# A change to a kernel

A Trainium2 kernel in raw Bass. Each change is traced through the code before it is run; then its result is given, and at the end why.

## The inputs

The reference program's inputs, by name, type and shape:

~~~text
L0_attn_x: float32 [2, 4096, 512]
L0_attn_time_maa_x: float32 [512]
L0_attn_time_maa: float32 [4, 1, 1, 512]
L0_attn_maa_w1: float32 [128, 512]
L0_attn_maa_w2: float32 [4, 32, 512]
L0_attn_decay_w1: float32 [64, 512]
L0_attn_decay_w2: float32 [64, 512]
L0_attn_aaa_w1: float32 [16, 512]
L0_attn_aaa_w2: float32 [16, 512]
L0_attn_kkk_w1: float32 [16, 512]
L0_attn_kkk_w2: float32 [16, 512]
L0_attn_gate_w1: float32 [128, 512]
L0_attn_gate_w2: float32 [128, 512]
L0_attn_ma_w1: float32 [16, 512]
L0_attn_ma_w2: float32 [16, 512]
L0_attn_mk_w1: float32 [16, 512]
L0_attn_mk_w2: float32 [16, 512]
L0_attn_time_decay: float32 [512]
L0_attn_time_faaaa: float32 [512]
L0_attn_time_aaaaa: float32 [512]
L0_attn_time_misc_a: float32 [512]
L0_attn_time_misc_k: float32 [512]
L0_attn_Wr: float32 [512, 512]
L0_attn_Wk: float32 [512, 512]
L0_attn_Wv: float32 [512, 512]
L0_attn_Wo: float32 [512, 512]
L0_attn_ln_w: float32 [512]
L0_attn_ln_b: float32 [512]
L0_ffn_weight_q: int8 [512, 512]
L0_ffn_weight_scale: float32 [512]
L0_ffn_bias: float32 [512]
~~~

## The kernel

This version passes the check below. Parts that the changes do not touch are left out, as marked.

~~~python
from contextlib import ExitStack
import concourse.bass as bass
from concourse import mybir
F32 = mybir.dt.float32
BF16 = mybir.dt.bfloat16
I32 = mybir.dt.int32
ALU = mybir.AluOpType
ACT = mybir.ActivationFunctionType
AX = mybir.AxisListType
P = 128
HS = 32
CHUNK = 32
HALF = CHUNK // 2
TB = 64
DECAY_SCALE = -0.6065306597126334
LN_EPS = 1e-5
GN_EPS = 64e-5
KK_FLOOR = 1e-24
SIG_FLOOR = 2.0 ** -60
SS_SCALE = 2.0 ** 20
LN_SS_SCALE = 20 * 0.6931471805599453
Q_EPS = 1e-6
ROUND = 1.5 * 2.0 ** 23
ONE_ROW = 96
def count(i, per_tile, k):
    return i * per_tile + k
def rwkv_ffn_kernel(nc, a, out):
    B, T, C = a["x"].shape
    KB = C // P
    QH = P // HS
    NC = TB // CHUNK
    G = KB * B * NC
    GS = KB * B
    TOK = B * TB
    W = KB * TOK
    NT = T // TB
    assert TOK == P and W == 512 and C % P == 0
    with ExitStack() as ctx:
        def sb(name, shape, dt=F32):
            return ctx.enter_context(nc.sbuf_tensor(name, shape, dt))
        def sem(name):
            return ctx.enter_context(nc.semaphore(name))
# ... lines 43 to 51 left out
        DEC, AAA, MA, KKK, MK = range(5)
# ... lines 53 to 77 left out
        mix = sb("mix", [P, KB, B, TB])
        lo = sb("lo", [P, TOK])
        XWA, XK, XV, XRG = range(4)
# ... lines 81 to 130 left out
        banks = [ctx.enter_context(nc.psum_tensor(f"bank{n}", [P, 512], F32)) for n in range(8)]
        fb, ob, rb = banks[:3], banks[3], banks[4:]
        MIX_BANK = (2, 0, 2, 2)
# ... lines 134 to 178 left out
        LIN = 64
        assert R1 <= LIN and LIN + 2 * R2 <= ONE_ROW
        RG = a["maa_w2"].shape[1]
# ... lines 182 to 197 left out
        ALL_LOADED = 16 * (len(plain_loads) + len(padded_loads))
        N_ZEROED = 4
        block = ctx.enter_context(nc.Block())
        GH, SH = G // 2, GS // 2
        U_AT = SH * 3 * CHUNK
        def quad(h):
            return slice(HS * h, HS * h + HS)
        def half(h):
            return slice(GH * h, GH * h + GH)
        def step_half(h):
            return slice(SH * h, SH * h + SH)
        def pairs(bank):
            return bank[:].rearrange("p (g j t) -> p g j t", j=2, t=CHUNK)
        def singles(bank, n=0):
            return bank[:, n * GH * HS:(n + 1) * GH * HS].rearrange("p (g t) -> p g t", t=HS)
        RHS, OUT, NEW = range(3)
        def step_bank(c, h):
            return rb[2 + h] if c == 0 else rb[h]
        def step_part(bank, part):
            return bank[:, 0:U_AT].rearrange("p (g j t) -> p g j t", j=3, t=CHUNK)[:, :, part, :]
        def solutions(bank):
            return bank[:, U_AT:].rearrange("p (g t) -> p g t", t=HS)
        def step(c, h):
            return 2 * c + h + 1
        STEPS = 2 * NC
        @block.sync
        def _(sp):
            def load_x(i):
                sp.wait_ge(v_xn, count(i, 1, 0))
                for b in range(B):
                    sp.dma_start(xin[b * TB:(b + 1) * TB, :], x_tiles[i, b]).then_inc(x_loaded, 16)
# ... lines 229 to 234 left out
            def store(m):
                sp.wait_ge(g_out, count(m, 1, 1))
                for b in range(B):
                    sp.dma_start(out_tiles[m, b], o_sb[b * TB:(b + 1) * TB, :]).then_inc(stored, 16)
# ... lines 239 to 259 left out
        def _(pool):
            steps = [0]
            def then(ins):
                steps[0] += 1
                ins.then_inc(pool_const, 1)
                pool.wait_ge(pool_const, steps[0])
# ... lines 266 to 279 left out
            def keep(t, base, per_row, per_col, compare=ALU.is_ge, fill=0.0):
                then(pool.affine_select(out=t, in_=t, compare_op=compare, fill=fill, base=base,
                                        pattern=[[per_col, t.shape[1]]], channel_multiplier=per_row))
# ... lines 283 to 298 left out
            def mul(out_, in0, in1):
                return nc.gpsimd.tensor_tensor(out_, in0, in1, ALU.mult)
            def add(out_, in0, in1):
                return nc.gpsimd.tensor_tensor(out_, in0, in1, ALU.add)
            def norm_rstd(i):
                pool.wait_ge(v_st1, count(i, 3, 3))
                nc.gpsimd.tensor_tensor(rs1[:, 1:2], rs1[:, 0:1], minus_half[:], ALU.pow).then_inc(g_rs1, 1)
            def mixed_inputs(i, first, last):
                for n in range(first, last + 1):
                    pool.wait_ge(v_xm, count(i, 4, n + 1))
                    add(xm[n][:], xm[n][:], xT[:, :, :, 1:]).then_inc(g_xm, 1)
# ... lines 310 to 328 left out
            def cross_part(m, h):
                g = half(h)
                mul(et[:, g], mt[:, g], mask_cross_T[:].unsqueeze(1).to_broadcast([P, GH, CHUNK])).then_inc(g_et, 1)
# ... lines 332 to 337 left out
            def bonus(m):
                pool.wait_ge(v_q, count(m, 1, 1))
                mul(qk, aq[:, :, 1, :], kt[:]).then_inc(g_qk, 1)
# ... lines 341 to 345 left out
            def add_bonus(n):
                pool.wait_ge(v_z2, count(n, 1, 1))
                add(yc[:], yc[:], rkv[:]).then_inc(g_z3, 1)
            def norm2_rstd(n):
                pool.wait_ge(v_st2, count(n, 3, 3))
                nc.gpsimd.tensor_tensor(rs2[:, 1:2], rs2[:, 0:1], minus_half[:], ALU.pow).then_inc(g_rs2, 1)
                add(x2b[:], xres[:], ffn_bias[:]).then_inc(g_x2b, 1)
            def finish_rows(n):
                pool.wait_ge(g_x2b, count(n, 1, 1))
                pool.wait_ge(v_ffn, count(n, 1, 1))
                add(o_sb[:], o_sb[:], x2b[:]).then_inc(g_out, 1)
            def tile_step(i, mix=True, project=True, solve=True, finish=True):
# ... lines 358 to 376 left out
                if mix:
                    mixed_inputs(j, XWA, XK)
                if solve:
                    for h in range(2):
# ... lines 381 to 383 left out
                if mix:
                    mixed_inputs(j, XV, XRG)
                if finish:
                    finish_rows(n)
# ... lines 388 to 398 left out
        def _(act):
            def run(out_, in_, func, **kw):
                return nc.scalar.activation(out_, in_, func, **kw)
            def front_transposed(i):
                act.wait_ge(g_xm, count(i, 4, 0))
                act.wait_ge(v_mix, count(i, 1, 0))
                run(xT[:, :, :, 0:1], xT[:, :, :, TB:TB + 1], ACT.Copy).then_inc(a_carry, 1)
                act.wait_ge(a_carry, count(i, 1, 1))
                act.wait_ge(p_xT, count(i, 1, 1))
                run(xT[:, :, :, 1:], fb[0][:].rearrange("p (k b t) -> p k b t", k=KB, b=B),
                    ACT.Copy).then_inc(a_xT, 1)
            def low_rank(i):
                act.wait_ge(p_lo, count(i, 1, 1))
                run(lo[:], fb[1][:, 0:TOK], ACT.Tanh).then_inc(a_lo, 1)
            def hidden(i, n):
                act.wait_ge(p_hid, count(i, 2, n + 1))
                bank = fb[n]
                run(hid[n][0:LIN, :], bank[0:LIN, 0:TOK], ACT.Tanh)
                run(hid[n][LIN:, :], bank[LIN:, 0:TOK], ACT.Identity, bias=one_row[LIN:, :]).then_inc(a_hid, 1)
            def gate_hidden(i):
                act.wait_ge(p_hg, count(i, 1, 1))
                run(hid[2][:], fb[1][:, 0:TOK], ACT.Tanh).then_inc(a_hg, 1)
# ... lines 421 to 424 left out
            def decay_gate(i):
                act.wait_ge(p_z, count(i, 1, 1))
                run(z[:], fb[2][:], ACT.Copy).then_inc(a_z, 1)
                run(sig[:], fb[2][:], ACT.Sigmoid).then_inc(a_sig, 1)
            def squares(i):
                act.wait_ge(v_kk, count(i, 1, 1))
                run(sq[:], kk[:], ACT.Square).then_inc(a_sq, 1)
# ... lines 432 to 435 left out
            def ma_gate(i):
                act.wait_ge(p_ma, count(i, 1, 1))
                run(gma[:], fb[1][:], ACT.Sigmoid).then_inc(a_ma, 1)
            def mk_gate(i):
                act.wait_ge(p_mk, count(i, 1, 1))
                run(gmk[:], fb[0][:], ACT.Sigmoid).then_inc(a_mk, 1)
# ... lines 442 to 446 left out
            def exponentials(i):
                act.wait_ge(a_lnss, count(i, 1, 1))
                run(rn[:], rn[:], ACT.Exp, scale=-0.5, bias=ss_shift[:]).then_inc(a_rn, 1)
                act.wait_ge(v_cum, count(i, 1, 1))
                run(pinv[:], cum[:], ACT.Exp, scale=-DECAY_SCALE).then_inc(a_pinv, 1)
                cum_c = cum[:].rearrange("p (g t) -> p g t", t=CHUNK)
                act.wait_ge(v_pl, count(i, 1, 0))
                run(pdec[:, :, 1:], cum_c, ACT.Exp, scale=DECAY_SCALE).then_inc(a_p, 1)
            def key_decay(i):
                act.wait_ge(v_wm, count(i, 1, 1))
                run(z[:], z[:], ACT.Exp).then_inc(a_ew, 1)
            def queries(i):
                act.wait_ge(p_r, count(i, 1, 1))
                act.wait_ge(v_q, count(i, 1, 0))
                run(r_raw, fb[1][:].rearrange("p (g t) -> p g t", t=CHUNK), ACT.Copy).then_inc(a_r, 1)
            def values(i):
                act.wait_ge(p_v, count(i, 1, 1))
                act.wait_ge(v_kept, count(i, 1, 0))
                run(val[:], fb[2][:], ACT.Copy).then_inc(a_v, 1)
            def power(m, h, ready, done):
                act.wait_ge(ready, count(m, 2, h + 1))
                run(pw[:, half(h), 0, :], pairs(rb[h])[:, :, 0, :], ACT.Copy).then_inc(done, 1)
            def power1(m, h):
                act.wait_ge(p_p1, count(m, 2, h + 1))
                run(pw[:, half(h), 0, :], singles(rb[h]), ACT.Copy).then_inc(a_p1, 1)
            def cross(m, h):
                act.wait_ge(p_et, count(m, 2, h + 1))
                run(mt[:, half(h)], singles(rb[h], 1), ACT.Copy).then_inc(a_et, 1)
            def solution(m, c, h):
                act.wait_ge(p_u, count(m, STEPS, step(c, h)))
                run(u_sb[:, step_half(h)], solutions(step_bank(c, h)), ACT.Copy).then_inc(a_u, 1)
            def outputs(m, c, h):
                act.wait_ge(v_snew, count(m, STEPS, step(c, h)))
                act.wait_ge(p_yc, count(m, 1, 0))
                run(y_sb[:].rearrange("p (g c t) -> p g c t", c=NC, t=CHUNK)[:, step_half(h), c, :],
                    step_part(step_bank(c, h), OUT), ACT.Copy).then_inc(a_y, 1)
            def output_gate(m):
                act.wait_ge(p_g, count(m, 1, 1))
                act.wait_ge(v_yg, count(m, 1, 0))
                run(gate[:], fb[0][:], ACT.Copy).then_inc(a_g, 1)
            def centred(n):
                act.wait_ge(p_yc, count(n, 1, 1))
                run(ysq[:], ob[:], ACT.Square).then_inc(a_ysq, 1)
                run(yc[:], ob[:], ACT.Copy).then_inc(a_yc, 1)
            def log_variance(n):
                act.wait_ge(p_var, count(n, 1, 1))
                run(gn_rstd[:], ob[:], ACT.Ln, bias=gn_eps[:]).then_inc(a_lnv, 1)
            def inverse_deviation(n):
                act.wait_ge(a_lnv, count(n, 1, 1))
                run(gn_rstd[:], gn_rstd[:], ACT.Exp, scale=-0.5).then_inc(a_rstd, 1)
            def quantised(n):
                act.wait_ge(p_qT, count(n, 1, 1))
                run(qT[:], ob[:].bitcast(BF16)[:, 0:W].rearrange("p (k t) -> p k t", k=KB),
                    ACT.Copy).then_inc(a_qT, 1)
            def tile_step(i, mix=True, project=True, solve=True, finish=True):
                j, m, n = i + 1, i - 1, i - 2
                if finish:
                    centred(n)
                if project:
                    keys(i)
                    squares(i)
                    decay_gate(i)
                    a_gate(i)
                if solve:
                    power1(m, 0)
                if project:
                    ma_gate(i)
                if solve:
                    power1(m, 1)
                if project:
                    mk_gate(i)
                if solve:
                    power(m, 0, p_p2, a_p2)
                    power(m, 1, p_p2, a_p2)
                    power(m, 0, p_p3, a_p3)
                if finish:
                    log_variance(n)
                if project:
                    logarithms(i)
                if solve:
                    power(m, 1, p_p3, a_p3)
                if finish:
                    inverse_deviation(n)
                if project:
                    queries(i)
                    exponentials(i)
                    key_decay(i)
                if solve:
                    cross(m, 0)
                    cross(m, 1)
                if project:
                    values(i)
                if mix:
                    front_transposed(j)
                    low_rank(j)
                if solve:
                    for h in range(2):
                        solution(m, 0, h)
                    output_gate(m)
                    for h in range(2):
                        outputs(m, 0, h)
                if project:
                    gate_hidden(i)
                if solve:
                    for h in range(2):
                        solution(m, 1, h)
                    for h in range(2):
                        outputs(m, 1, h)
                if mix:
                    for h in range(2):
                        hidden(j, h)
                if finish:
                    quantised(n)
            act.wait_ge(loaded, ALL_LOADED)
            act.wait_ge(const_done, 2)
            tile_step(-1, project=False, solve=False, finish=False)
            tile_step(0, solve=False, finish=False)
            tile_step(1, finish=False)
            with act.Fori(2, NT - 1) as i:
                tile_step(i)
            tile_step(NT - 1, mix=False)
            tile_step(NT, mix=False, project=False)
            tile_step(NT + 1, mix=False, project=False, solve=False)
        @block.vector
        def _(dve):
            V = nc.vector
            def tt(out_, in0, in1, op):
                return V.tensor_tensor(out_, in0, in1, op)
            def by_chunk(t):
                return t[:].rearrange("p (g t) -> p g t", t=CHUNK)
            def norm_input(i):
                dve.wait_ge(x_loaded, count(i, 32, 32))
                V.bn_stats(bn1[:], xin[:]).then_inc(v_st1, 1)
                dve.wait_ge(v_st1, count(i, 3, 1))
                V.memset(rs1[:], 0.0)
                V.bn_aggr(mv1[:], bn1[:]).then_inc(v_st1, 1)
                dve.wait_ge(v_st1, count(i, 3, 2))
                V.tensor_scalar(rs1[:, 0:1], mv1[:, 1:2], LN_EPS, None, ALU.add).then_inc(v_st1, 1)
            def normalised(i):
                dve.wait_ge(g_rs1, count(i, 1, 1))
                dve.wait_ge(p_xT, count(i, 1, 0))
                V.tensor_scalar(xn[:], xin[:], mv1[:, 0:1], rs1[:, 1:2], ALU.subtract,
                                ALU.mult).then_inc(v_xn, 1)
            def shift_mix(i):
                dve.wait_ge(a_xT, count(i, 1, 1))
                tt(xx[:], xT[:, :, :, 0:TB], xT[:, :, :, 1:], ALU.subtract).then_inc(v_xx, 1)
                dve.wait_ge(v_xx, count(i, 1, 1))
                for k in range(KB):
                    ins = V.scalar_tensor_tensor(mix[:, k], xx[:, k], maa_x[:, k:k + 1], xT[:, k, :, 1:],
                                                 ALU.mult, ALU.add)
                ins.then_inc(v_mix, 1)
            def mixed_inputs(i, first, last):
                for n in range(first, last + 1):
                    dve.wait_ge(p_xm, count(i, 4, n + 1))
                    g = (1, 2, 3, 0)[n]
                    bank = fb[MIX_BANK[n]]
                    for k in range(KB):
                        ins = V.scalar_tensor_tensor(
                            xm[n][:, k], bank[:, k * TOK:(k + 1) * TOK].rearrange("p (b t) -> p b t", b=B),
                            maa[:, g, k:k + 1], xx[:, k], ALU.add, ALU.mult)
                    ins.then_inc(v_xm, 1)
            def removal_keys(i):
                dve.wait_ge(p_kkk, count(i, 1, 1))
                dve.wait_ge(a_k, count(i, 1, 1))
                tt(kk[:], fb[1][:], kraw[:], ALU.add).then_inc(v_kk, 1)
            def decay_sums(i):
                dve.wait_ge(a_sig, count(i, 1, 1))
                V.tensor_scalar(lnsig[:], sig[:], SIG_FLOOR, None, ALU.max).then_inc(v_sigc, 1)
                V.tensor_tensor_scan(cum[:], chunk_reset[:], sig[:], 0.0, ALU.mult, ALU.add).then_inc(v_cum, 1)
            def key_norm(i):
                dve.wait_ge(p_ss, count(i, 1, 1))
                V.tensor_scalar(rn[:], fb[2][:], KK_FLOOR, None, ALU.max).then_inc(v_ss, 1)
# ... lines 619 to 622 left out
            def key_decay(i):
                dve.wait_ge(a_lnsig, count(i, 1, 1))
                tt(z[:], z[:], lnsig[:], ALU.min).then_inc(v_w, 1)
                dve.wait_ge(v_w, count(i, 1, 1))
                dve.wait_ge(a_mk, count(i, 1, 1))
                V.scalar_tensor_tensor(z[:], z[:], -0.5, gmk[:], ALU.add, ALU.mult).then_inc(v_wm, 1)
            def removal_directions(i):
                dve.wait_ge(a_rn, count(i, 1, 1))
                dve.wait_ge(v_kk, count(i, 1, 1))
                tt(kk[:], kk[:], rn[:], ALU.mult).then_inc(v_kkn, 1)
# ... lines 633 to 644 left out
            def enter(m):
                dve.wait_ge(a_p, count(m, 1, 1))
                V.tensor_copy(plast[:].unsqueeze(2), pdec[:, :, CHUNK:]).then_inc(v_pl, 1)
# ... lines 648 to 661 left out
            def scores_b(m, h):
                dve.wait_ge(p_sb, count(m, 2, h + 1))
                V.transpose(mt[:, half(h)], pairs(rb[h])[:, :, 0, :]).then_inc(v_mt, 1)
                masked(pm[:, half(h), 0:2, :], rb[h], mask_b).then_inc(v_pm, 1)
            def scores_k(m, h):
                dve.wait_ge(p_sk, count(m, 2, h + 1))
                masked(km[:, half(h), 0:2, :], rb[2 + h], mask_k).then_inc(v_km, 1)
            def transpose_power(m, h, ready, done):
                dve.wait_ge(ready, count(m, 2, h + 1))
                V.transpose(pt[:, half(h)], pw[:, half(h), 0, :]).then_inc(done, 1)
            def add_power(m, h, done):
                tt(pw[:, half(h), 1, :], pairs(rb[h])[:, :, 1, :], pw[:, half(h), 1, :], ALU.add).then_inc(done, 1)
            def half_inverse(m, h):
                dve.wait_ge(p_t3, count(m, 2, h + 1))
                tt(pw[:, half(h), 1, :], singles(rb[h]), pw[:, half(h), 1, :], ALU.add).then_inc(v_t3, 1)
                dve.wait_ge(v_t3, count(m, 2, h + 1))
                V.transpose(pt[:, half(h)], pw[:, half(h), 1, :]).then_inc(v_t3T, 1)
            def inverse(m, h):
                dve.wait_ge(p_t, count(m, 2, h + 1))
                tt(pw[:, half(h), 1, :], singles(rb[h]), pw[:, half(h), 1, :], ALU.add).then_inc(v_t, 1)
            def right_hand_sides(m, c, h):
                dve.wait_ge(p_rhs, count(m, STEPS, step(c, h)))
                V.transpose(rhs_sb[:, step_half(h)], step_part(step_bank(c, h), RHS)).then_inc(v_rhs, 1)
# ... lines 685 to 691 left out
            def bonus(m):
                dve.wait_ge(p_rk, count(m, 1, 1))
                dve.wait_ge(g_z3, count(m, 1, 0))
                tt(by_chunk(rkv), by_chunk(fb[1]), val_kept, ALU.mult).then_inc(v_rkv, 1)
            def head_norm(n):
                dve.wait_ge(a_rstd, count(n, 1, 1))
                tt(yc[:], yc[:], gn_rstd[:], ALU.mult).then_inc(v_z1, 1)
                dve.wait_ge(v_z1, count(n, 1, 1))
                for k in range(KB):
                    c = slice(k * TOK, (k + 1) * TOK)
                    ins = V.tensor_scalar(yc[:, c], yc[:, c], ln_w[:, k:k + 1], ln_b[:, k:k + 1], ALU.mult,
                                          ALU.add)
                ins.then_inc(v_z2, 1)
            def gate_heads(n):
                dve.wait_ge(g_z3, count(n, 1, 1))
                dve.wait_ge(a_g, count(n, 1, 1))
                tt(yc[:], yc[:], gate[:], ALU.mult).then_inc(v_yg, 1)
            def residual(n):
                dve.wait_ge(p_o, count(n, 1, 1))
                dve.wait_ge(res_loaded, count(n, 32, 32))
                tt(xres[:], ob[:], xres[:], ALU.add).then_inc(v_x2, 1)
                dve.wait_ge(v_x2, count(n, 1, 1))
                V.bn_stats(bn2[:], xres[:]).then_inc(v_st2, 1)
                dve.wait_ge(v_st2, count(n, 3, 1))
                V.memset(rs2[:], 0.0)
                V.bn_aggr(mv2[:], bn2[:]).then_inc(v_st2, 1)
                dve.wait_ge(v_st2, count(n, 3, 2))
                V.tensor_scalar(rs2[:, 0:1], mv2[:, 1:2], LN_EPS, None, ALU.add).then_inc(v_st2, 1)
            def quantise(n):
                dve.wait_ge(g_rs2, count(n, 1, 1))
                V.tensor_scalar(x2n[:], xres[:], mv2[:, 0:1], rs2[:, 1:2], ALU.subtract, ALU.mult).then_inc(v_x2n, 1)
                dve.wait_ge(v_x2n, count(n, 1, 1))
                V.tensor_reduce(qs[:, 0:1], x2n[:], AX.X, ALU.max, apply_absolute_value=True).then_inc(v_qs, 1)
                dve.wait_ge(v_qs, count(n, 3, 1))
                V.tensor_scalar(qs[:, 1:2], qs[:, 0:1], Q_EPS, 1.0 / 127.0, ALU.max, ALU.mult).then_inc(v_qs, 1)
                dve.wait_ge(v_qs, count(n, 3, 2))
                V.reciprocal(qs[:, 2:3], qs[:, 1:2]).then_inc(v_qs, 1)
                dve.wait_ge(v_qs, count(n, 3, 3))
                V.tensor_scalar(x2n[:], x2n[:], qs[:, 2:3], ROUND, ALU.mult, ALU.add).then_inc(v_q1, 1)
                dve.wait_ge(v_q1, count(n, 1, 1))
                V.tensor_scalar(q_bf[:], x2n[:], ROUND, 127.0, ALU.subtract, ALU.min).then_inc(v_q2, 1)
            def feed_forward(n):
                dve.wait_ge(p_ffn, count(n, 1, 1))
                V.scalar_tensor_tensor(o_sb[:], ob[:], qs[:, 1:2], ffn_scale[:], ALU.mult,
                                       ALU.mult).then_inc(v_ffn, 1)
            def tile_step(i, mix=True, project=True, solve=True, finish=True):
                j, m, n = i + 1, i - 1, i - 2
                if solve:
                    enter(m)
                    scores_b(m, 0)
                    token_major_values(m)
                    scores_b(m, 1)
                if mix:
                    norm_input(j)
                if solve:
                    scores_k(m, 0)
                if project:
                    removal_keys(i)
                if mix:
                    normalised(j)
                if solve:
                    scores_k(m, 1)
                if project:
                    decay_sums(i)
                if solve:
                    transpose_power(m, 0, a_p1, v_p1T)
                    transpose_power(m, 1, a_p1, v_p1T)
                if project:
                    key_gate(i)
                if solve:
                    token_major_keys(m)
                    transpose_power(m, 0, a_p2, v_p2T)
                    add_power(m, 0, v_t1)
                if project:
                    key_norm(i)
                if solve:
                    transpose_power(m, 1, a_p2, v_p2T)
                    add_power(m, 1, v_t1)
                    transpose_power(m, 0, a_p3, v_p3T)
                    add_power(m, 0, v_t2)
                if project:
                    key_decay(i)
                if solve:
                    transpose_power(m, 1, a_p3, v_p3T)
                    add_power(m, 1, v_t2)
                    half_inverse(m, 0)
                if finish:
                    head_norm(n)
                if solve:
                    half_inverse(m, 1)
                if project:
                    removal_directions(i)
                if mix:
                    shift_mix(j)
                if solve:
                    inverse(m, 0)
                if finish:
                    gate_heads(n)
                if mix:
                    mixed_inputs(j, XWA, XWA)
                if solve:
                    inverse(m, 1)
                    right_hand_sides(m, 0, 0)
                    bonus(m)
                    right_hand_sides(m, 0, 1)
                if mix:
                    mixed_inputs(j, XK, XK)
                if solve:
                    update_state(m, 0, 0)
                if mix:
                    mixed_inputs(j, XV, XV)
                if finish:
                    residual(n)
                if solve:
                    update_state(m, 0, 1)
                    for h in range(2):
                        right_hand_sides(m, 1, h)
                if mix:
                    mixed_inputs(j, XRG, XRG)
                if finish:
                    quantise(n)
                if project:
                    decayed(i)
                if solve:
                    for h in range(2):
                        update_state(m, 1, h)
                if finish:
                    feed_forward(n)
            dve.wait_ge(loaded, ALL_LOADED)
            dve.wait_ge(const_done, 1)
            V.tensor_copy(w_ffn[:], w_ffn_int[:, :, :, 0])
            for k in range(KB):
                V.tensor_scalar(head_f[:, k, :], head_ones[:], faaaa[:, k:k + 1], None, ALU.mult)
            V.tensor_scalar(head_avg[:], head_ones[:], 1.0 / HS, None, ALU.mult).then_inc(dve_const, 1)
            dve.wait_ge(dve_const, 1)
            tt(head_center[:], ident[:], head_avg[:], ALU.subtract).then_inc(const_done, 1)
            tile_step(-1, project=False, solve=False, finish=False)
            tile_step(0, solve=False, finish=False)
            tile_step(1, finish=False)
            with dve.Fori(2, NT - 1) as i:
                tile_step(i)
            tile_step(NT - 1, mix=False)
            tile_step(NT, mix=False, project=False)
            tile_step(NT + 1, mix=False, project=False, solve=False)
        @block.tensor
        def _(pe):
            mm = nc.tensor.matmul
            def full(bank, weights, x, blocks, n=TOK):
                for o in blocks:
                    for k in range(KB):
                        ins = mm(bank[:, o * n:(o + 1) * n], weights[:, k, o * P:(o + 1) * P],
                                 x[:, k].rearrange("p b t -> p (b t)"), start=(k == 0), stop=(k == KB - 1))
                return ins
            def second(bank, weights, hidden, blocks):
                for o in blocks:
                    ins = mm(bank[:, o * TOK:(o + 1) * TOK], weights[:, o * P:(o + 1) * P], hidden[:],
                             start=True, stop=True)
                return ins
            def systems(groups):
                return [(n, g, quad(h)) for n, g in groups for h in range(QH)]
            def half_systems(h):
                return systems([(n, GH * h + n) for n in range(GH)])
            def part_systems(h, part):
                return half_systems(h)[part * GH * QH // 2:(part + 1) * GH * QH // 2]
            def step_systems(c, h):
                return systems([(j, (SH * h + j) * NC + c) for j in range(SH)])
            def hold():
                pe.sem_inc(pe_turns, 1)
            def transposed_input(i):
                pe.wait_ge(v_xn, count(i, 1, 1))
                pe.wait_ge(a_mk, count(i, 1, 0))
                for k in range(KB):
                    ins = nc.tensor.transpose(fb[0][:, k * TOK:(k + 1) * TOK], xn[:, k * P:(k + 1) * P], ident[:])
                ins.then_inc(p_xT, 1)
            def low_rank(i):
                pe.wait_ge(v_mix, count(i, 1, 1))
                pe.wait_ge(a_r, count(i, 1, 0))
                full(fb[1], w_maa1, mix, [0]).then_inc(p_lo, 1)
            def mixed_input(i, n, blocks):
                if blocks[0] == 0:
                    if n == XWA:
                        pe.wait_ge(a_lo, count(i, 1, 1))
                        pe.wait_ge(a_v, count(i, 1, 0))
                    if n == XV:
                        pe.wait_ge(v_xm, count(i, 4, XWA + 1))
                    if n == XRG:
                        pe.wait_ge(v_xm, count(i, 4, XV + 1))
                ins = second(fb[MIX_BANK[n]], w_maa2[:, (1, 2, 3, 0)[n], :], lo, blocks)
                if blocks[-1] == KB - 1:
                    ins.then_inc(p_xm, 1)
            def hidden(i, n):
                x, w = ((xm[XWA], w_hwa), (xm[XK], w_hk))[n]
                pe.wait_ge(g_xm, count(i, 4, n + 1))
                if n == 1:
                    pe.wait_ge(a_hg, count(i, 1, 0))
                full(fb[n], w, x, [0]).then_inc(p_hid, 1)
            def keys(i, blocks):
                if blocks[0] == 0:
                    pe.wait_ge(a_hid, count(i, 2, 1))
                    pe.wait_ge(g_xm, count(i, 4, XK + 1))
                ins = full(fb[0], w_k, xm[XK], blocks)
                if blocks[-1] == KB - 1:
                    ins.then_inc(p_k, 1)
# ... lines 895 to 900 left out
            def decay_gate(i, blocks):
                if blocks[0] == 0:
                    pe.wait_ge(v_xm, count(i, 4, XRG + 1))
                ins = second(fb[2], w2[:, DEC, :], hid[0], blocks)
                if blocks[-1] == KB - 1:
                    ins.then_inc(p_z, 1)
# ... lines 907 to 912 left out
            def ma_gate(i, blocks):
                if blocks[0] == 0:
                    pe.wait_ge(v_kk, count(i, 1, 1))
                ins = second(fb[1], w2[:, MA, :], hid[0], blocks)
                if blocks[-1] == KB - 1:
                    ins.then_inc(p_ma, 1)
            def key_norm(i):
                pe.wait_ge(a_sq, count(i, 1, 1))
                pe.wait_ge(a_sig, count(i, 1, 1))
                mm(fb[2][:], head_ones[:], sq[:], start=True, stop=True).then_inc(p_ss, 1)
            def mk_gate(i, blocks):
                if blocks[0] == 0:
                    pe.wait_ge(a_a, count(i, 1, 1))
                ins = second(fb[0], w2[:, MK, :], hid[1], blocks)
                if blocks[-1] == KB - 1:
                    ins.then_inc(p_mk, 1)
            def queries(i, blocks):
                if blocks[0] == 0:
                    pe.wait_ge(g_xm, count(i, 4, XRG + 1))
                    pe.wait_ge(a_ma, count(i, 1, 1))
                ins = full(fb[1], w_r, xm[XRG], blocks)
                if blocks[-1] == KB - 1:
                    ins.then_inc(p_r, 1)
            def gate_hidden(i):
                pe.wait_ge(v_rkv, count(i, 1, 0))
                full(fb[1], w_gate1, xm[XRG], [0]).then_inc(p_hg, 1)
            def values(i, blocks):
                if blocks[0] == 0:
                    pe.wait_ge(g_xm, count(i, 4, XV + 1))
                    pe.wait_ge(v_ss, count(i, 1, 1))
                ins = full(fb[2], w_v, xm[XV], blocks)
                if blocks[-1] == KB - 1:
                    ins.then_inc(p_v, 1)
            def bonus(m, blocks):
                if blocks[0] == 0:
                    pe.wait_ge(g_qk, count(m, 1, 1))
                for k in blocks:
                    ins = mm(fb[1][:, k * TOK:(k + 1) * TOK], head_f[:, k, :],
                             qk[:, k * B * NC:(k + 1) * B * NC].rearrange("p g t -> p (g t)"),
                             start=True, stop=True)
                if blocks[-1] == KB - 1:
                    ins.then_inc(p_rk, 1)
            def output_gate(m, blocks):
                if blocks[0] == 0:
                    pe.wait_ge(a_hg, count(m, 1, 1))
                ins = second(fb[0], w_gate2, hid[2], blocks)
                if blocks[-1] == KB - 1:
                    ins.then_inc(p_g, 1)
# ... lines 961 to 965 left out
            def scores_b(m, h, part):
                if h == 0 and part == 0:
                    pe.wait_ge(v_q, count(m, 1, 1))
                    pe.wait_ge(a_y, count(m, STEPS, 0))
                    hold()
                ins = scores(rb[h], h, part, bt)
                if part == 1:
                    ins.then_inc(p_sb, 1)
            def scores_k(m, h, part):
                if h == 0 and part == 0:
                    pe.wait_ge(v_k, count(m, 1, 1))
                    hold()
                ins = scores(rb[2 + h], h, part, kt)
                if part == 1:
                    ins.then_inc(p_sk, 1)
            def power1(m, h):
                pe.wait_ge(g_pt, count(m, 2, h + 1))
                pe.wait_ge(v_pm, count(m, 2, h + 1))
                hold()
                for n, g, q in half_systems(h):
                    ins = mm(rb[h][q, HS * n:HS * n + HS], pt[q, g, :], pm[q, g, 0, :], start=True, stop=True)
                ins.then_inc(p_p1, 1)
# ... lines 988 to 1002 left out
            def power2(m, h, part):
                square_and_apply(m, h, part, v_p1T, g_t0, p_p2)
            def power3(m, h, part):
                square_and_apply(m, h, part, v_p2T, v_t1, p_p3)
            def half_inverse(m, h):
                pe.wait_ge(v_p3T, count(m, 2, h + 1))
                pe.wait_ge(v_t2, count(m, 2, h + 1))
                hold()
                product(h, 0, pt, lambda q, g: pw[q, g, 1, :]).then_inc(p_t3, 1)
            def cross(m, h):
                pe.wait_ge(g_et, count(m, 2, h + 1))
                pe.wait_ge(v_t3, count(m, 2, h + 1))
                hold()
                product(h, 1, et, lambda q, g: pw[q, g, 1, :]).then_inc(p_et, 1)
            def inverse(m, h):
                pe.wait_ge(a_et, count(m, 2, h + 1))
                pe.wait_ge(v_t3T, count(m, 2, h + 1))
                hold()
                product(h, 0, pt, lambda q, g: mt[q, g, :]).then_inc(p_t, 1)
            def from_values(m, c, h):
                bank = step_bank(c, h)
                if h == 0:
                    pe.wait_ge(v_klT, count(m, 1, 1))
                pe.wait_ge(v_km, count(m, 2, h + 1))
                if c == 1:
                    pe.wait_ge(v_t, count(m, 2, h + 1))
                hold()
                for j, g, q in step_systems(c, h):
                    mm(bank[q, 3 * CHUNK * j:3 * CHUNK * (j + 1)], vT[q, g, :], km[q, g].rearrange("p j t -> p (j t)"),
                       start=(j == 0), stop=False, skip_group_check=True)
            def from_state(m, c, h):
                bank, old = step_bank(c, h), state[c % 2]
                pe.wait_ge(v_state, count(m, STEPS, step(c, h)))
                hold()
                for j, g, q in step_systems(c, h):
                    ins = mm(bank[q, 3 * CHUNK * j:3 * CHUNK * j + 2 * CHUNK], old[q, SH * h + j, :],
                             aq[q, g].rearrange("p j t -> p (j t)"), start=False, stop=False, skip_group_check=True)
                ins.then_inc(p_rhs, 1)
            def solve_step(m, c, h):
                bank = step_bank(c, h)
                pe.wait_ge(v_t, count(m, 2, h + 1))
                pe.wait_ge(v_rhs, count(m, STEPS, step(c, h)))
                hold()
                for j, g, q in step_systems(c, h):
                    ins = mm(bank[q, U_AT + HS * j:U_AT + HS * (j + 1)], pw[q, g, 1, :], rhs_sb[q, SH * h + j, :],
                             start=False, stop=True, skip_group_check=True)
                ins.then_inc(p_u, 1)
            def from_solutions(m, c, h):
                bank = step_bank(c, h)
                if c == 0 and h == 0:
                    pe.wait_ge(v_blT, count(m, 1, 1))
                pe.wait_ge(a_u, count(m, STEPS, step(c, h)))
                hold()
                for j, g, q in step_systems(c, h):
                    ins = mm(bank[q, 3 * CHUNK * j + CHUNK:3 * CHUNK * (j + 1)], u_sb[q, SH * h + j, :],
                             pm[q, g, 1:3].rearrange("p j t -> p (j t)"), start=False, stop=True,
                             skip_group_check=True)
                ins.then_inc(p_s, 1)
            def centre_heads(n):
                pe.wait_ge(a_y, count(n, STEPS, STEPS))
                pe.wait_ge(v_ffn, count(n, 1, 0))
                mm(ob[:], head_center[:], y_sb[:], start=True, stop=True).then_inc(p_yc, 1)
            def head_variance(n):
                pe.wait_ge(a_yc, count(n, 1, 1))
                mm(ob[:], head_avg[:], ysq[:], start=True, stop=True).then_inc(p_var, 1)
            def project_out(n, blocks):
                if blocks[0] == 0:
                    pe.wait_ge(v_yg, count(n, 1, 1))
                for k in blocks:
                    ins = mm(ob[:], yc[:, k * TOK:(k + 1) * TOK], w_o[:, k, :], start=(k == 0), stop=(k == KB - 1))
                if blocks[-1] == KB - 1:
                    ins.then_inc(p_o, 1)
            def quantised(n):
                pe.wait_ge(v_q2, count(n, 1, 1))
                for k in range(KB):
                    ins = nc.tensor.transpose(ob[:].bitcast(BF16)[:, k * TOK:(k + 1) * TOK],
                                              q_bf[:, k * P:(k + 1) * P], ident_bf[:])
                ins.then_inc(p_qT, 1)
            def feed_forward(n):
                pe.wait_ge(a_qT, count(n, 1, 1))
                for k in range(KB):
                    ins = mm(ob[:], qT[:, k, :], w_ffn[:, k, :], start=(k == 0), stop=(k == KB - 1))
                ins.then_inc(p_ffn, 1)
            def tile_step(i, mix=True, project=True, solve=True, finish=True):
                j, m, n = i + 1, i - 1, i - 2
                if project:
                    keys(i, [0])
                    keys(i, [1])
                    keys(i, [2])
                    keys(i, [3])
                if solve:
                    scores_b(m, 0, 0)
                if finish:
                    centre_heads(n)
                if solve:
                    scores_b(m, 0, 1)
                if project:
                    removal_keys(i, [0, 1])
                if solve:
                    scores_b(m, 1, 0)
                if project:
                    removal_keys(i, [2, 3])
                if solve:
                    scores_b(m, 1, 1)
                if project:
                    decay_gate(i, [0, 1])
                    decay_gate(i, [2, 3])
                if solve:
                    scores_k(m, 0, 0)
                    scores_k(m, 0, 1)
                if finish:
                    head_variance(n)
                if solve:
                    scores_k(m, 1, 0)
                if project:
                    a_gate(i, [0, 1])
                    a_gate(i, [2, 3])
                if solve:
                    scores_k(m, 1, 1)
                if project:
                    ma_gate(i, [0, 1])
                if solve:
                    power1(m, 0)
                if project:
                    ma_gate(i, [2, 3])
                    key_norm(i)
                if solve:
                    power1(m, 1)
                if project:
                    mk_gate(i, [0, 1])
                if solve:
                    power2(m, 0, 0)
                if project:
                    mk_gate(i, [2, 3])
                if solve:
                    power2(m, 0, 1)
                if project:
                    queries(i, [0])
                if solve:
                    power2(m, 1, 0)
                if project:
                    queries(i, [1])
                if solve:
                    power2(m, 1, 1)
                    power3(m, 0, 0)
                if project:
                    queries(i, [2])
                if solve:
                    power3(m, 0, 1)
                if project:
                    queries(i, [3])
                if solve:
                    power3(m, 1, 0)
                if project:
                    values(i, [0])
                if solve:
                    power3(m, 1, 1)
                    half_inverse(m, 0)
                if project:
                    values(i, [1])
                if solve:
                    half_inverse(m, 1)
                if project:
                    values(i, [2])
                if solve:
                    cross(m, 0)
                if project:
                    values(i, [3])
                if solve:
                    cross(m, 1)
                if mix:
                    transposed_input(j)
                    low_rank(j)
                if solve:
                    from_values(m, 0, 0)
                if mix:
                    mixed_input(j, XWA, [0, 1])
                if solve:
                    inverse(m, 0)
                if mix:
                    mixed_input(j, XWA, [2, 3])
                    mixed_input(j, XK, [0, 1])
                if solve:
                    from_values(m, 0, 1)
                if mix:
                    mixed_input(j, XK, [2, 3])
                if solve:
                    bonus(m, [0, 1])
                    inverse(m, 1)
                    bonus(m, [2, 3])
                if finish:
                    project_out(n, [0])
                if solve:
                    from_state(m, 0, 0)
                    from_state(m, 0, 1)
                if finish:
                    project_out(n, [1])
                if solve:
                    from_values(m, 1, 0)
                if mix:
                    mixed_input(j, XV, [0, 1])
                    mixed_input(j, XV, [2, 3])
                if solve:
                    solve_step(m, 0, 0)
                    solve_step(m, 0, 1)
                if finish:
                    project_out(n, [2])
                if solve:
                    from_values(m, 1, 1)
                if finish:
                    project_out(n, [3])
                if solve:
                    from_solutions(m, 0, 0)
                if mix:
                    pe.wait_ge(v_xm, count(j, 4, XK + 1))
                if solve:
                    output_gate(m, [0, 1])
                    from_solutions(m, 0, 1)
                    output_gate(m, [2, 3])
                    from_state(m, 1, 0)
                if project:
                    gate_hidden(i)
                if solve:
                    from_state(m, 1, 1)
                if mix:
                    mixed_input(j, XRG, [0, 1])
                if solve:
                    solve_step(m, 1, 0)
                if mix:
                    mixed_input(j, XRG, [2, 3])
                if solve:
                    pe.wait_ge(a_g, count(m, 1, 1))
                    solve_step(m, 1, 1)
                if mix:
                    hidden(j, 0)
                if solve:
                    from_solutions(m, 1, 0)
                    from_solutions(m, 1, 1)
                if mix:
                    hidden(j, 1)
                if finish:
                    quantised(n)
                    feed_forward(n)
            pe.wait_ge(loaded, ALL_LOADED)
            pe.wait_ge(const_done, 2)
            tile_step(-1, project=False, solve=False, finish=False)
            tile_step(0, solve=False, finish=False)
            tile_step(1, finish=False)
            with pe.Fori(2, NT - 1) as i:
                tile_step(i)
            tile_step(NT - 1, mix=False)
            tile_step(NT, mix=False, project=False)
            tile_step(NT + 1, mix=False, project=False, solve=False)
def kernel(**inputs):
    import numpy as np
    import concourse.bacc as bacc
    from concourse.bass_utils import run_bass_kernel_spmd
    def turned(v):
        return np.ascontiguousarray(np.asarray(v).T)
    def by_channel(v):
        v = np.asarray(v)
        v = v.reshape(*v.shape[:-1], v.shape[-1] // P, P)
        return np.ascontiguousarray(np.moveaxis(v, -1, 0))
    given = {n.removeprefix("L0_attn_").removeprefix("L0_ffn_"): np.asarray(v) for n, v in inputs.items()}
    laid = {}
    for n, v in given.items():
        if n in ("maa_w1", "decay_w1", "aaa_w1", "kkk_w1", "gate_w1", "ma_w1", "mk_w1", "Wr", "Wk", "Wv", "Wo",
                 "weight_q"):
            v = turned(v)
        elif n == "time_maa":
            v = by_channel(v.reshape(4, -1))
        elif n in ("time_maa_x", "time_faaaa", "ln_w", "ln_b"):
            v = by_channel(v)
        elif n in ("time_decay", "time_aaaaa", "time_misc_a", "time_misc_k"):
            v = v.reshape(1, -1)
        laid[n] = np.ascontiguousarray(v.astype(np.int64) if v.dtype.kind in "iu" else v)
    nc = bacc.Bacc("TRN2", target_bir_lowering=False, num_devices=1)
    arrays, args = {}, {}
    for n, v in laid.items():
        arrays[f"in_{n}"] = v
        args[n] = nc.dram_tensor(f"in_{n}", v.shape, mybir.dt.from_np(v.dtype), kind="ExternalInput").ap()
    out = nc.dram_tensor("out", laid["x"].shape, F32, kind="ExternalOutput").ap()
    rwkv_ffn_kernel(nc, args, out)
    r = run_bass_kernel_spmd(nc, [arrays], core_ids=[0])
    return r.results[0]["out"]
~~~

## The check

Each version is built for the chip and then run in the instruction-level simulator with its race detector on. The run must end, and the outputs must be finite and agree with the reference within bounds. A version can fail by a data race, a semaphore race, a deadlock, NaN or inf, wrong values, a read of memory that it has not written, or a refusal by the build. The simulator fills memory that was never written with NaN and refuses most reads of bytes that still belong to an earlier tile.

## Change 1, to the kernel above

~~~diff
--- before.py
+++ after.py
@@ -519,6 +519,8 @@
                     power(m, 0, p_p2, a_p2)
                     power(m, 1, p_p2, a_p2)
                     power(m, 0, p_p3, a_p3)
+                if mix:
+                    front_transposed(j)
                 if finish:
                     log_variance(n)
                 if project:
@@ -537,7 +539,6 @@
                 if project:
                     values(i)
                 if mix:
-                    front_transposed(j)
                     low_rank(j)
                 if solve:
                     for h in range(2):
@@ -774,6 +775,9 @@
                 if solve:
                     transpose_power(m, 1, a_p3, v_p3T)
                     add_power(m, 1, v_t2)
+                if mix:
+                    shift_mix(j)
+                if solve:
                     half_inverse(m, 0)
                 if finish:
                     head_norm(n)
@@ -781,8 +785,6 @@
                     half_inverse(m, 1)
                 if project:
                     removal_directions(i)
-                if mix:
-                    shift_mix(j)
                 if solve:
                     inverse(m, 0)
                 if finish:
@@ -1106,9 +1108,11 @@
                     scores_b(m, 1, 1)
                 if project:
                     decay_gate(i, [0, 1])
+                if solve:
+                    scores_k(m, 0, 0)
+                if project:
                     decay_gate(i, [2, 3])
                 if solve:
-                    scores_k(m, 0, 0)
                     scores_k(m, 0, 1)
                 if finish:
                     head_variance(n)
@@ -1125,10 +1129,10 @@
                     power1(m, 0)
                 if project:
                     ma_gate(i, [2, 3])
+                if solve:
+                    power1(m, 1)
+                if project:
                     key_norm(i)
-                if solve:
-                    power1(m, 1)
-                if project:
                     mk_gate(i, [0, 1])
                 if solve:
                     power2(m, 0, 0)
@@ -1140,53 +1144,56 @@
                     queries(i, [0])
                 if solve:
                     power2(m, 1, 0)
+                if mix:
+                    transposed_input(j)
                 if project:
                     queries(i, [1])
                 if solve:
                     power2(m, 1, 1)
+                if project:
+                    queries(i, [2])
+                if solve:
                     power3(m, 0, 0)
                 if project:
-                    queries(i, [2])
+                    queries(i, [3])
                 if solve:
                     power3(m, 0, 1)
                 if project:
-                    queries(i, [3])
+                    values(i, [0])
                 if solve:
                     power3(m, 1, 0)
                 if project:
-                    values(i, [0])
+                    values(i, [1])
                 if solve:
                     power3(m, 1, 1)
+                if project:
+                    values(i, [2])
+                if solve:
                     half_inverse(m, 0)
                 if project:
-                    values(i, [1])
+                    values(i, [3])
                 if solve:
                     half_inverse(m, 1)
-                if project:
-                    values(i, [2])
+                if mix:
+                    low_rank(j)
                 if solve:
                     cross(m, 0)
-                if project:
-                    values(i, [3])
+                if mix:
+                    mixed_input(j, XWA, [0, 1])
                 if solve:
                     cross(m, 1)
                 if mix:
-                    transposed_input(j)
-                    low_rank(j)
+                    mixed_input(j, XWA, [2, 3])
                 if solve:
                     from_values(m, 0, 0)
                 if mix:
-                    mixed_input(j, XWA, [0, 1])
+                    mixed_input(j, XK, [0, 1])
                 if solve:
                     inverse(m, 0)
                 if mix:
-                    mixed_input(j, XWA, [2, 3])
-                    mixed_input(j, XK, [0, 1])
+                    mixed_input(j, XK, [2, 3])
                 if solve:
                     from_values(m, 0, 1)
-                if mix:
-                    mixed_input(j, XK, [2, 3])
-                if solve:
                     bonus(m, [0, 1])
                     inverse(m, 1)
                     bonus(m, [2, 3])
@@ -1194,52 +1201,55 @@
                     project_out(n, [0])
                 if solve:
                     from_state(m, 0, 0)
+                if finish:
+                    project_out(n, [1])
+                if solve:
                     from_state(m, 0, 1)
-                if finish:
-                    project_out(n, [1])
+                if mix:
+                    mixed_input(j, XV, [0, 1])
                 if solve:
                     from_values(m, 1, 0)
                 if mix:
-                    mixed_input(j, XV, [0, 1])
                     mixed_input(j, XV, [2, 3])
                 if solve:
                     solve_step(m, 0, 0)
+                if finish:
+                    project_out(n, [2])
+                if solve:
                     solve_step(m, 0, 1)
                 if finish:
-                    project_out(n, [2])
+                    project_out(n, [3])
                 if solve:
                     from_values(m, 1, 1)
-                if finish:
-                    project_out(n, [3])
-                if solve:
+                if mix:
+                    pe.wait_ge(v_xm, count(j, 4, XK + 1))
+                if solve:
+                    output_gate(m, [0, 1])
                     from_solutions(m, 0, 0)
-                if mix:
-                    pe.wait_ge(v_xm, count(j, 4, XK + 1))
-                if solve:
-                    output_gate(m, [0, 1])
+                    output_gate(m, [2, 3])
                     from_solutions(m, 0, 1)
-                    output_gate(m, [2, 3])
+                if project:
+                    gate_hidden(i)
+                if solve:
                     from_state(m, 1, 0)
-                if project:
-                    gate_hidden(i)
+                if mix:
+                    mixed_input(j, XRG, [0, 1])
                 if solve:
                     from_state(m, 1, 1)
                 if mix:
-                    mixed_input(j, XRG, [0, 1])
+                    mixed_input(j, XRG, [2, 3])
                 if solve:
                     solve_step(m, 1, 0)
-                if mix:
-                    mixed_input(j, XRG, [2, 3])
-                if solve:
                     pe.wait_ge(a_g, count(m, 1, 1))
+                if mix:
+                    hidden(j, 0)
+                if solve:
                     solve_step(m, 1, 1)
                 if mix:
-                    hidden(j, 0)
+                    hidden(j, 1)
                 if solve:
                     from_solutions(m, 1, 0)
                     from_solutions(m, 1, 1)
-                if mix:
-                    hidden(j, 1)
                 if finish:
                     quantised(n)
                     feed_forward(n)
~~~

### Trace

1. The hunks, in order.
 - ACT: `front_transposed(j)` (fb[0] into xT; a_carry, a_xT) moves up behind `power(m, 0, p_p3, a_p3)`; `low_rank(j)` stays after `values(i)`.
 - DVE: `shift_mix(j)` (xx, mix; v_xx, v_mix) moves ahead of `half_inverse(m, 0)`.
 - PE: `scores_k(m, 0, 0)` goes between the `decay_gate` halves; `power1(m, 1)` goes before `key_norm(i)`.
 - PE: `transposed_input(j)` (fb[0], p_xT) goes between queries [0] and [1]; queries and values blocks (fb[1], fb[2]) each move earlier.
 - PE: `low_rank(j)` (fb[1], p_lo) goes before `cross(m, 0)`; `mixed_input(j, XWA, [0, 1])` (fb[2]) goes between the two `cross` calls (rb banks, p_et); XK and later blocks shift.
 - PE: project_out (ob), XV, output_gate, gate_hidden, XRG, hidden and the final solve steps are re-interleaved.

2. Is fb[0] free for the early transpose? `pe.wait_ge(a_mk, count(i, 1, 0))` is called with j, so for i=1 it needs a_mk >= 2, reached when ACT `mk_gate(1)` completes. PE `mk_gate(i, [2, 3])` is issued before it and ACT's read precedes its p2 copies. v_xn >= 3 comes from DVE `normalised(2)`, placed before the power work. Printed waits cover this bank; Pool's placement of `norm_rstd` is left out.

3. Can ACT overwrite xT too early? `act.wait_ge(g_xm, count(i, 4, 0))` at j=2 asks for 8, so all four Pool adds of tiles 0 and 1 are complete. `act.wait_ge(v_mix, count(i, 1, 0))` asks for 2, the mix of tile 1. The carry copy is ordered by a_carry >= 3. Both readers are covered.

4. Can the moved `shift_mix(2)` stall DVE? It needs a_xT >= 3. ACT reaches `front_transposed` after p_p3 for half 0. PE `power3(m, 0, 1)` is issued after `transposed_input`, and its inputs v_p2T and v_t1 come earlier on DVE. No cycle shows here. Old mix was read by PE `low_rank(1)`; PE matmuls complete in program order according to the Trainium skill's page "TensorE: Matmul & The Clock Gate", and p_xT of tile 2 is later, so the overwrite is ordered through a_xT.

5. Does `low_rank(2)` on PE get its inputs? It waits v_mix >= 3, supplied by `shift_mix(2)` before DVE `half_inverse`, and `a_r` >= 2, supplied by ACT `queries(1)`. That ACT call follows `power(0, 1, p_p3, a_p3)` and needs p_r >= 2, from queries [3], already issued. PE can pass, and p_lo becomes 3.

6. Who raises a_lo before the second `cross`? New PE order in step i=1 (j=2, m=0) is `low_rank(2)`, `cross(0, 0)`, `mixed_input(2, XWA, [0, 1])`, `cross(0, 1)`. The mixed input has blocks[0] == 0 and n == XWA, so it executes `pe.wait_ge(a_lo, count(i, 1, 1))`, needing a_lo >= 3, and `pe.wait_ge(a_v, count(i, 1, 0))`, needing a_v >= 2. Steps -1 and 0 supplied only two a_lo increments (tiles 0 and 1); `values(0)` supplied one a_v.

7. ACT order in the same step is `cross(0, 0)`, `cross(0, 1)`, `values(1)`, `low_rank(2)`. The second call executes `act.wait_ge(p_et, count(m, 2, h + 1))`, needing p_et >= 2. PE `cross(0, 0)` gives 1. The second increment comes from `product(h, 1, et, ...).then_inc(p_et, 1)` in `cross(0, 1)`, behind the a_lo wait. The third a_lo comes only from `run(lo[:], fb[1][:, 0:TOK], ACT.Tanh).then_inc(a_lo, 1)`, behind the p_et wait. The body of `product` is left out, but the increment is printed outside it.

8. Could either wait be satisfied otherwise? PE and ACT each execute their waits in stream order; queue depth does not carry later instructions past an unmet sequencer wait. LDWEIGHTS pull-ahead does not perform `cross(0, 1)`. Both increments have one printed producer. The cycle is closed in both directions. Previously both `cross` calls preceded XWA, and ACT was free to reach `low_rank`.

9. Does it bite before step 1? Step -1 has only mix: ACT `front_transposed(0)`, `low_rank(0)` match PE order. Step 0 has no solve, hence no `cross`. Both can pass this point.

10. Remaining places. `hidden(j, 0)` on fb[0] still follows `pe.wait_ge(a_g, count(m, 1, 1))`. The early output_gate still follows the v_xm wait for XK, and its first half waits a_hg. `hidden(j, 1)` keeps `a_hg`, which covers gate_hidden's fb[1] read. `key_norm` keeps a_sq and a_sig. These late orders are not reached in step 1; no race appears ahead of the stall.

11. Weighed up: one certain fault, on every schedule, at the first step having both mix and solve. PE waits for a_lo = 3 while ACT waits for p_et = 2. The forecast is a deadlock.

Verdict before the run: it deadlocks (chance of passing: 2 in 100).

### Result

The version deadlocked.

~~~text
DeadlockException: Deadlock detected!
simulate(): machine quiescent with 19 timeline(s) still parked — deadlock:
  core 0 I-1202: parked on SemWait { wait: SyncWait { sync_type: semaphore, id: 173, ant_name: Some("p_t"), wait_mode: sem_ge_imm, wait_value: Some(1), wait_reg: None }, receive_overhead_ns: 7 }
  core 0 I-2518: parked on SemWait { wait: SyncWait { sync_type: semaphore, id: 142, ant_name: Some("a_lo"), wait_mode: sem_ge_imm, wait_value: Some(3), wait_reg: None }, receive_overhead_ns: 12 }
  core 0 I-386: parked on SemWait { wait: SyncWait { sync_type: semaphore, id: 127, ant_name: Some("v_xm"), wait_mode: sem_ge_imm, wait_value: Some(9), wait_reg: None }, receive_overhead_ns: 35 }
[cut]
~~~

## Trying a fix

Steps 6 and 7 found it: a_lo, value 3, is the PE wait of `mixed_input(2, XWA, [0, 1])`. The p_t wait for 1 is DVE `inverse(0, 0)` and v_xm for 9 Pool's XWA add, both downstream. The list is cut. XWA must follow both crosses, since a_v also needs ACT `values`.

~~~diff
--- before.py
+++ after.py
@@ -1179,9 +1179,8 @@
                 if solve:
                     cross(m, 0)
+                if solve:
+                    cross(m, 1)
                 if mix:
                     mixed_input(j, XWA, [0, 1])
-                if solve:
-                    cross(m, 1)
-                if mix:
                     mixed_input(j, XWA, [2, 3])
                 if solve:
~~~

PE now raises p_et for both halves before it waits for a_lo and a_v, so ACT passes both crosses, `values` and `low_rank`. XWA still precedes `from_values(m, 0, 0)`, earlier than before the change, and its a_lo wait still guards fb[1] before `bonus`. No count moves. The later interleavings were never reached; their printed waits look ordered. Left-out Pool and `update_state` lines carry the remaining risk. Chance of passing: 88 in 100.

The patched version passed the check.

The run confirms that raising both `p_et` increments before the `a_lo` and `a_v` waits cures the deadlock in the check; the patched version was not run on a chip. It gives up only the first XWA half between the two `cross` calls. "XWA must follow both crosses" is too strong: by the printed waits, ACT's `values(i)` and `low_rank(j)` could instead precede its second `cross`. The other hunks were not tested alone.

## Why change 1 failed

The deciding rule comes from the code: each stream meets its waits in order, so an increment behind an unmet wait cannot release a wait that it is needed for. Before the change both PE `cross` calls stood ahead of XWA, which protected the `a_lo` wait and the `a_v` wait alike. A chip would hang too (not run): the Trainium skill's "Debugging Trainium Hangs" names unsatisfiable semaphore waits as a cause.

The trace in hindsight. The real cause was reached, and steps 6 and 7 decided it. The parked `a_lo` wait confirms step 6; the `p_et` half rests on the printed code. Two details are loose, and neither bears on the verdict. Step 1 says that the queries blocks each move earlier, but queries [0] stays in place and queries [1] now stands behind `transposed_input(j)`; only [2] and [3] move earlier. Step 10 counts `key_norm` among orders not reached in step 1, but PE issues `key_norm(1)` before the stalled wait. Step 6 listed the `a_v` wait, but step 7 did not follow it; `values(1)` also stood behind ACT's `cross(0, 1)`, a second edge of the same cycle. Steps 2 and 7 named left-out lines without resting the verdict on them. The patched version settles the doubts of steps 2 to 5 and 10 for the check only.

To carry over. When blocks are reordered on one engine, take each wait that now stands ahead of an increment and check that the engine supplying it does not first wait for that increment, directly or through other engines. Do this for every wait in the moved call, here both `a_lo` and `a_v`.
